# A change to a kernel

A Trainium2 kernel in Tile for eight cores. Each change is traced through the code before it is run; then its result is given, and at the end why.

## The inputs

From the reference program:

~~~python
kernel_name = 'mk_cond_seq_d1_seqx_r2_4a9d24'
~~~

The reference program's inputs, by name, type and shape, before any split over the cores:

~~~text
x: bfloat16 [2, 2048, 512]
cond_1024: bfloat16 [2, 512]
L0_cond_w_scale: bfloat16 [512, 512]
L0_cond_w_offset: bfloat16 [512, 512]
L0_cond_wq: bfloat16 [512, 512]
L0_cond_wk: bfloat16 [512, 512]
L0_cond_wv: bfloat16 [512, 512]
L0_cond_wo: bfloat16 [512, 512]
L0_cond_mlp_ln_scale: bfloat16 [512]
L0_cond_w1: bfloat16 [512, 2048]
L0_cond_w2: bfloat16 [2048, 512]
~~~

## The kernel

This version passes the check below. Parts that the changes do not touch are left out, as marked.

~~~python
import numpy as np
from concourse import mybir
import concourse.bass as bass
AF = mybir.ActivationFunctionType
OP = mybir.AluOpType
AX = mybir.AxisListType
f32 = mybir.dt.float32
bf16 = mybir.dt.bfloat16
f16 = mybir.dt.float16
L, D, NH, KD, MLP = 2048, 512, 16, 32, 2048
NT = L // 128
NCH = 4
SC = float(1.0 / np.sqrt(512.0))
SHIFT = 70.0
VS = 2.0 ** -10
EPS = 1e-5
GROUPS = [list(range(8))]
LAG = 3
LO, HI = 2.0 ** -112, 1e34
def input_shard_spec():
    return {}
def _rope_tables():
    inv = (10000.0 ** (-np.arange(0, KD, 2, dtype=np.float32) / KD)).astype(np.float32)
    ang = np.arange(L, dtype=np.float32)[:, None] * inv[None, :]
    c, s = np.cos(ang), np.sin(ang)
    cos = np.tile(np.repeat(c, 2, axis=1).T, (4, 1))
    sin = np.tile(np.stack([-s, s], axis=2).reshape(L, KD).T, (4, 1))
    tab = np.stack([cos, sin], axis=1).astype(np.float16)
    return np.ascontiguousarray(tab.reshape(128, 2, NCH, 512).transpose(2, 0, 1, 3))
def _exact_path(tc, ins, out, rope_dram, ident_dram, mask_dram):
# ... lines 31 to 37 left out
    ):
        ident = cp.tile([128, 128], f16, name="xident")
        nc.sync.dma_start(ident[:], ident_dram[:, :])
        identb = cp.tile([128, 128], bf16, name="xidentb")
        nc.vector.tensor_copy(identb[:], ident[:])
        mask = cp.tile([128, 4], f32, name="xmask")
        nc.sync.dma_start(mask[:], mask_dram[:, :])
        nhalf = cp.tile([128, 1], f32, name="xnhalf")
        nc.vector.memset(nhalf[:], -0.5)
        lnw = cp.tile([128, 4], bf16, name="xlnw")
        nc.sync.dma_start(lnw[:], ins["L0_cond_mlp_ln_scale"][:].rearrange("(k p) -> p k", p=128))
        hT = cp.tile([128, 4, L], f16, name="xhT")
        qk = [cp.tile([128, 4, L], f16, name=f"xqk{m}") for m in range(2)]
        Vx = cp.tile([128, NT, 512], bf16, name="xV")
        qm = cp.tile([128, L], f16, name="xqm")
        yall = hT[:].rearrange("p k l -> p (k l)").rearrange("p (t c) -> p t c", c=512)
        def stats(xin):
            st = wp.tile([128, 6], f32, name="xst", tag="xst")
            nc.vector.bn_stats(st[:], xin)
            mv = wp.tile([128, 2], f32, name="xmv", tag="xmv")
            nc.vector.bn_aggr(mv[:], st[:])
            ve = wp.tile([128, 1], f32, name="xve", tag="xve")
            nc.vector.tensor_scalar(ve[:], mv[:, 1:2], EPS, None, OP.add)
            rs = wp.tile([128, 1], f32, name="xrs", tag="xrs")
            nc.gpsimd.tensor_tensor(rs[:], ve[:], nhalf[:], OP.pow)
            return mv, rs
        def transposed(src, idt, dt, dst):
            tp = pp.tile([128, 4, 128], dt, name="xtp", tag="xb", bufs=2)
            for k in range(4):
                nc.tensor.transpose(tp[:, k, :], src[:, 128 * k:128 * k + 128], idt[:])
            nc.vector.tensor_copy(dst, tp[:])
        with tc.For_i(0, 2) as bb:
            xb = x[bass.ds(bb, 1), :, :].rearrange("o l d -> (o l) d")
            condT = wp.tile([128, 4], bf16, name="xcond", tag="xcond")
            nc.sync.dma_start(condT[:], cond[bass.ds(bb, 1), :].rearrange("o (k p) -> p (o k)", p=128))
            mods = []
            for nm in ("L0_cond_w_scale", "L0_cond_w_offset"):
                w = wp.tile([128, 4, 512], bf16, name="xwm", tag="xwm")
                nc.sync.dma_start(w[:], wv3(nm))
                ps = pp.tile([128, 512], f32, name="xps", tag="xa", bufs=2)
                cb_ = wp.tile([128, 4, 128], bf16, name="xcb", tag="xcb")
# ... lines 79 to 81 left out
                md = wp.tile([128, 512], f32, name="xmd", tag=f"xmd{len(mods)}", bufs=1)
                nc.vector.tensor_copy(md[:], ps[:])
                mods.append(md)
            with tc.For_i(0, NT) as t:
                xt = wp.tile([128, 512], bf16, name="xxt", tag="xxt")
                nc.sync.dma_start(xt[:], xb[bass.ds(t * 128, 128), :])
                mv, rs = stats(xt[:])
                h = wp.tile([128, 512], f32, name="xh", tag="xh")
                nc.vector.tensor_scalar(h[:], xt[:], mv[:, 0:1], rs[:], OP.subtract, OP.mult)
                nc.vector.tensor_tensor(h[:], h[:], mods[0][:], OP.mult)
                h16 = wp.tile([128, 512], f16, name="xh16", tag="xh16")
                nc.vector.tensor_tensor(h16[:], h[:], mods[1][:], OP.add)
                transposed(h16, ident, f16, hT[:, :, bass.ds(t * 128, 128)])
            for m, nm in enumerate(("L0_cond_wq", "L0_cond_wk")):
                w = wp.tile([128, 4, 512], bf16, name="xwm", tag="xwm")
                nc.sync.dma_start(w[:], wv3(nm))
                wB = wp.tile([128, 4, 512], bf16, name="xwB", tag="xwB", bufs=1)
# ... lines 99 to 101 left out
                with tc.For_i(0, NCH) as j:
                    rp = wp.tile([128, 2, 512], f16, name="xrp", tag="xrp")
                    nc.sync.dma_start(rp[:], rope_dram[bass.ds(j, 1), :, :, :].rearrange("o p a f -> (o p) a f"))
                    for cb in range(4):
                        ts = []
                        for i, ww in enumerate((w, wB)):
                            ps = pp.tile([128, 512], f32, name="xps", tag="xa", bufs=2)
                            for k in range(4):
                                nc.tensor.matmul(ps[:], ww[:, k, 128 * cb:128 * cb + 128], hT[:, k, bass.ds(j * 512, 512)], start=(k == 0), stop=(k == 3))
                            tt = wp.tile([128, 512], f32, name="xtt", tag=f"xtt{i}")
# ... lines 112 to 114 left out
            w = wp.tile([128, 4, 512], bf16, name="xwm", tag="xwm")
            nc.sync.dma_start(w[:], wv3("L0_cond_wv"))
            with tc.For_i(0, NT) as t:
                ps = pp.tile([128, 512], f32, name="xps", tag="xa", bufs=2)
# ... lines 119 to 121 left out
            with tc.For_i(0, 4) as cb:
                with tc.For_i(0, 4) as hh:
                    mk = wp.tile([128, 1], f32, name="xmk", tag="xmk")
                    nc.vector.tensor_copy(mk[:], mask[:, bass.ds(hh, 1)])
                    nc.vector.tensor_scalar(qm[:], qk[0][:, bass.ds(cb, 1), :].rearrange("p o l -> p (o l)"), mk[:], None, OP.mult)
                    with tc.For_i(0, NT) as qt:
                        S = pp.tile([128, L], f32, name="xS", tag="xS", bufs=1)
# ... lines 129 to 131 left out
                        mx = wp.tile([128, 1], f32, name="xmx", tag="xmx")
                        nc.vector.reduce_max(mx[:], S[:], axis=AX.X)
                        nm_ = wp.tile([128, 1], f32, name="xnm", tag="xnm")
                        nc.vector.tensor_scalar(nm_[:], mx[:], -SC, None, OP.mult)
                        P = wp.tile([128, L], bf16, name="xP", tag="xP")
                        sm = wp.tile([128, 1], f32, name="xsm", tag="xsm")
                        nc.scalar.activation(P[:], S[:], AF.Exp, bias=nm_[:], scale=SC, accum_out=sm[:])
                        PT = wp.tile([128, 16, 128], bf16, name="xPT", tag="xPT")
                        for q4 in range(4):
                            transposed(P[:, 512 * q4:512 * q4 + 512], identb, bf16, PT[:, 4 * q4:4 * q4 + 4, :])
                        yp = pp.tile([128, 512], f32, name="xps", tag="xa", bufs=2)
                        for kt in range(NT):
                            nc.tensor.matmul(yp[:, 0:32], PT[:, kt, :], Vx[:, kt, bass.ds(cb * 128 + hh * 32, 32)], start=(kt == 0), stop=(kt == NT - 1))
                        rc = wp.tile([128, 1], f32, name="xrc", tag="xrc")
# ... lines 146 to 148 left out
            wo = wp.tile([128, 4, 512], bf16, name="xwm", tag="xwm")
            nc.sync.dma_start(wo[:], wv3("L0_cond_wo"))
            w1 = cp.tile([128, 4, MLP], bf16, name="xw1")
            nc.sync.dma_start(w1[:], wv3("L0_cond_w1"))
            w2 = cp.tile([128, 16, 512], bf16, name="xw2")
            nc.sync.dma_start(w2[:], wv3("L0_cond_w2"))
            with tc.For_i(0, NT) as t:
                xt = wp.tile([128, 512], bf16, name="xxt", tag="xxt")
                nc.sync.dma_start(xt[:], xb[bass.ds(t * 128, 128), :])
                yT = wp.tile([128, 4, 128], f16, name="xyT", tag="xyT")
                transposed(yall[:, bass.ds(t, 1), :].rearrange("p o c -> p (o c)"), ident, f16, yT[:])
                ps = pp.tile([128, 512], f32, name="xps", tag="xa", bufs=2)
                for k in range(4):
                    nc.tensor.matmul(ps[:], yT[:, k, :], wo[:, k, :], start=(k == 0), stop=(k == 3))
                x1 = wp.tile([128, 512], f32, name="xx1", tag="xx1")
                nc.vector.tensor_tensor(x1[:], ps[:], xt[:], OP.add)
                mv, rs = stats(x1[:])
                h16 = wp.tile([128, 512], f16, name="xh16", tag="xh16")
                nc.vector.tensor_scalar(h16[:], x1[:], mv[:, 0:1], rs[:], OP.subtract, OP.mult)
                h2T = wp.tile([128, 4, 128], f16, name="xh2T", tag="xh2T")
                transposed(h16, ident, f16, h2T[:])
                nc.vector.tensor_tensor(h2T[:], h2T[:], lnw[:].unsqueeze(2).to_broadcast([128, 4, 128]), OP.mult)
                H = pp.tile([128, L], f32, name="xS", tag="xS", bufs=1)
# ... lines 172 to 174 left out
                G = wp.tile([128, 16, 128], f16, name="xG", tag="xG")
                nc.scalar.activation(G[:].rearrange("p a b -> p (a b)"), H[:], AF.Gelu_apprx_tanh)
                ps = pp.tile([128, 512], f32, name="xps", tag="xa", bufs=2)
                for m in range(16):
                    nc.tensor.matmul(ps[:], G[:, m, :], w2[:, m, :], start=(m == 0), stop=(m == 15))
                ot = wp.tile([128, 512], bf16, name="xot", tag="xot")
                nc.vector.tensor_tensor(ot[:], ps[:], x1[:], OP.add)
                nc.sync.dma_start(out[bass.ds(bb, 1), bass.ds(t * 128, 128), :].rearrange("o t d -> (o t) d"), ot[:])
def kernel(tc, ins, outs):
# ... lines 184 to 186 left out
    pid = nc.partition_id()
    b = pid // 4
    g = pid % 4
    rope_dram = nc.inline_tensor(_rope_tables(), name="rope_tab")
    ident_dram = nc.inline_tensor(np.eye(128, dtype=np.float16), name="ident16")
    mask_dram = nc.inline_tensor(np.kron(np.eye(4), np.ones((32, 1))).astype(np.float32), name="head_mask")
    with tc.sbuf_pool(name="flagp", bufs=1) as fp:
        bad = fp.tile([1, 1], mybir.dt.int32, name="bad")
# ... lines 195 to 198 left out
def _fast_path(tc, ins, out, rope_dram, ident_dram, pid, b, g, bad):
# ... lines 200 to 205 left out
    ):
        ident = cp.tile([128, 128], f16, name="ident")
        condT = cp.tile([128, 4], bf16, name="condT")
        wsc = cp.tile([128, 4, 512], bf16, name="wsc")
        wof = cp.tile([128, 4, 512], bf16, name="wof")
        wraw = cp.tile([128, 4, 3, 128], bf16, name="wraw")
        wpB = cp.tile([128, 4, 2, 128], bf16, name="wpB")
        WA = cp.tile([128, 4, 2, 128], f16, name="WA")
        WB = cp.tile([128, 4, 2, 128], f16, name="WB")
        WV = cp.tile([128, 4, 128], f16, name="WV")
        xT0 = cp.tile([128, 8, 1, 4, 64], f16, name="xT0")
        xT1 = cp.tile([128, 8, 1, 4, 64], f16, name="xT1")
        xT23 = cp.tile([128, 8, 2, 4, 64], f16, name="xT23")
        xT = [xT0[:, :, 0, :, :], xT1[:, :, 0, :, :], xT23[:, :, 0, :, :], xT23[:, :, 1, :, :]]
        rope = [cp.tile([128, 2, 512], f16, name=f"rope{j}") for j in range(4)]
        qT = [cp.tile([128, 2, 512], f16, name=f"qT{j}") for j in range(4)]
        kT = [cp.tile([128, 2, 512], f16, name=f"kT{j}") for j in range(4)]
        V = [cp.tile([128, 4, 4, 33], bf16, name=f"V{j}") for j in range(4)]
        wo = cp.tile([128, 4, 512], bf16, name="wo")
        w1 = cp.tile([128, 4, MLP], bf16, name="w1")
        w2 = cp.tile([128, 16, 512], bf16, name="w2")
        lnw = cp.tile([128, 4], bf16, name="lnw")
        xres0 = cp.tile([128, 512], bf16, name="xres0")
        xres13 = cp.tile([128, 3, 512], bf16, name="xres13")
        xres = [xres0[:]] + [xres13[:, j, :] for j in range(3)]
        nhalf = cp.tile([128, 4], f32, name="nhalf")
        sane = cp.tile([128, 8], f32, name="sane")
        ones = cp.tile([128, 1], f16, name="ones")
        mpad = [cp.tile([128, 2, 4, 128], f16, name=f"mpad{j}") for j in range(2)]
        mx = cp.tile([128, NCH, 2, 4, 2], f32, name="mx")
        xo = x[:, :, :].rearrange("b (c r t) d -> b c (r t) d", c=NCH, r=8)
        wr = lambda nm: ins[nm][:, bass.ds(g * 128, 128)].rearrange("(k p) c -> p k c", p=128)
        state = {}
        def open_exchange(dst):
            cm = tc.collective(replica_groups=GROUPS, shared_outs=[dst], sems=1)
            state["cm"] = (cm, cm.__enter__(), dst)
        def run_exchange(out_ap, in_ap, between=None, **kw):
            cm, cc, dst = state.pop("cm")
            inc = cc.remote_dma_broadcast_einops(out_ap, in_ap, remote_sem=cc.sems[0], **kw)
            if between is not None:
                between()
            cc.wait_inc(cc.sems[0], inc, acquire=[dst])
            cm.__exit__(None, None, None)
        ET = mybir.EngineType
        order = tc.manual_schedule(engines={ET.PE, ET.Activation, ET.DVE, ET.Pool, ET.SP})
        order.__enter__()
        open_exchange(xT0[:])
        nc.sync.dma_start(xres0[0:64, :], xo[0, 0, bass.ds(pid * 64, 64), :])
# ... lines 254 to 258 left out
        for bb in range(2):
# ... lines 260 to 262 left out
        def loads_late():
            nc.sync.dma_start(rope[0][:], rope_dram[0])
            nc.sync.dma_start(wraw[:, :, 2, :], wr("L0_cond_wv"))
            for j in range(1, 4):
                nc.sync.dma_start(rope[j][:], rope_dram[j])
        w2v = ins["L0_cond_w2"][:, :].rearrange("(k p) c -> p k c", p=128)
        def load_wo():
            nc.sync.dma_start(lnw[:], ins["L0_cond_mlp_ln_scale"][:].rearrange("(k p) -> p k", p=128))
            nc.sync.dma_start(wo[:], ins["L0_cond_wo"][:, :].rearrange("(k p) c -> p k c", p=128))
        def load_w1(k):
            nc.sync.dma_start(w1[:, k, :], ins["L0_cond_w1"][128 * k:128 * k + 128, :])
        def load_w2(k):
            nc.sync.dma_start(w2[:, 4 * k:4 * k + 4, :], w2v[:, 4 * k:4 * k + 4, :])
# ... lines 276 to 280 left out
        warm = wp.tile([128, 128], f16, name="warm", tag="warm", bufs=1)
# ... lines 282 to 285 left out
        def swap_pairs(m):
            for h in range(2):
                nc.gpsimd.tensor_copy(wpB[:, :, m, :].rearrange("p k (i h) -> p k i h", h=2)[:, :, :, h],
                                      wraw[:, :, m, :].rearrange("p k (i h) -> p k i h", h=2)[:, :, :, 1 - h])
        def consts_late():
            for j in range(4):
                nc.gpsimd.memset(V[j][:, :, :, 32:33], VS)
            for jj in range(2):
                nc.gpsimd.memset(mpad[jj][:].bitcast(f32), 0.0)
        def ln_stats(xin):
            st = wp.tile([128, 6], f32, name="st", tag="st", bufs=4)
            nc.vector.bn_stats(st[:], xin)
            mv = wp.tile([128, 2], f32, name="mv", tag="mv", bufs=4)
            nc.vector.bn_aggr(mv[:], st[:])
            ve = wp.tile([128, 1], f32, name="ve", tag="ve", bufs=4)
            nc.vector.tensor_scalar(ve[:], mv[:, 1:2], EPS, None, OP.add)
            rs = wp.tile([128, 1], f32, name="rs", tag="rs", bufs=4)
            nc.gpsimd.tensor_tensor(rs[:], ve[:], nhalf[:, 0:1], OP.pow)
            return mv, rs
        def ln_apply(xin, h2, mv, rs):
            nc.vector.tensor_scalar(h2, xin, mv[:, 0:1], rs[:], OP.subtract, OP.mult)
        def share_norm(c, mvrs):
            xh = wp.tile([128, 512], f16, name="xh", tag="xh", bufs=4)
            ln_apply(xres[c], xh[:], *mvrs)
            return xh
        def send_tile(n):
            return wp.tile([128, 2, 4, n, 4, 64], f16, name="send", tag=f"send{n}", bufs=3 - n)
        def share_fill(send, i, xh, bb, cpy):
            tp = pp.tile([128, 4, 64], f16, name="tp", tag="S", bufs=3)
            for k in range(4):
                nc.tensor.transpose(tp[:, k, :], xh[64 * bb:64 * bb + 64, 128 * k:128 * k + 128], ident[64 * bb:64 * bb + 64, 64 * bb:64 * bb + 64])
            cpy(send[:, bb, :, i, :, :], tp[:].unsqueeze(1).to_broadcast([128, 4, 4, 64]))
        def share_run(dst, send, between=None):
            run_exchange(dst[:].rearrange("p r c k t -> p r (c k t)"), send[:].rearrange("p b d c k t -> p (b d) (c k t)"),
                         between, rearrange="R p S f -> S p R f")
        def proj_mm(m, j, w, dst):
            for k in range(4):
                nc.tensor.matmul(dst, w[:, k, m, :], xT[j][:, :, k, :], start=(k == 0), stop=(k == 3))
        def rtiles():
            t1 = wp.tile([128, 512], f16, name="t1", tag="t1", bufs=3)
            t2 = wp.tile([128, 512], f16, name="t2", tag="t2", bufs=3)
            return t1, t2
        def rope_half(m, j, h, src, dst):
            nc.vector.scalar_tensor_tensor(dst[:], src, cc_[:, 2 * h + m:2 * h + m + 1], rope[j][:, h, :], OP.add, OP.mult)
        def pad_add(eng, dst, t1, t2, p):
            for jj in range(2):
                h = 2 * p + jj
                eng.tensor_tensor(dst[64 * jj:64 * jj + 32, p, :], t1[32 * h:32 * h + 32, :], t2[32 * h:32 * h + 32, :], OP.add)
        def pad_dma(eng, dst, t1, t2):
            r = wp.tile([128, 512], f16, name="rr", tag="rr", bufs=3)
            eng.tensor_tensor(r[:], t1[:], t2[:], OP.add)
            for h in range(4):
                nc.sync.dma_start(dst[64 * (h % 2):64 * (h % 2) + 32, h // 2, :], r[32 * h:32 * h + 32, :])
        def vproj_mm(j, tag="m", bufs=1):
            vp = pp.tile([128, 4, 4, 32], f32, name="vp", tag=tag, bufs=bufs)
            vproj_part(vp, j, range(4))
            return vp
        def vproj_part(vp, j, ts):
            for t in ts:
                for k in range(4):
                    for hh in range(2):
                        nc.tensor.matmul(vp[64 * hh:64 * hh + 64, t, :, :].rearrange("p a b -> p (a b)"), xT[j][:, 2 * t + hh, k, :], WV[:, k, :],
                                         start=(k == 0), stop=(k == 3))
        wps = pp.tile([128, 128], f32, name="wps", tag="m", bufs=1)
        def dummy(n):
            for i in range(n):
                nc.tensor.matmul(wps[:], warm[:], warm[:], start=True, stop=True)
        dummy(40)
        mrs = [ln_stats(xres[0])]
        swap_pairs(1)
        swap_pairs(0)
        xh = [share_norm(0, mrs[0])]
        snd = send_tile(1)
        share_fill(snd, 0, xh[0], 0, nc.scalar.copy)
        share_fill(snd, 0, xh[0], 1, nc.vector.tensor_copy)
        def mark():
            nc.gpsimd.memset(rope[0][0:1, 0, 0:1], 0.0)
        share_run(xT0, snd, mark)
        open_exchange(xT1[:])
        loads_late()
        dummy(38)
        modp = pp.tile([128, 8], f32, name="modp", tag="acc", bufs=1)
# ... lines 368 to 371 left out
        for j in range(1, 4):
            mrs.append(ln_stats(xres[j]))
        scl = cp.tile([128, 4], f32, name="scl")
        nc.vector.tensor_copy(scl[:], modp[:, 0:4])
        for k in range(4):
            nc.vector.tensor_scalar(WA[:, k, :, :], wraw[:, k, 0:2, :], scl[:, k:k + 1], None, OP.mult)
        for k in range(4):
            nc.scalar.activation(WB[:, k, :, :], wpB[:, k, :, :], AF.Copy, scale=scl[:, k:k + 1])
        dummy(14)
        modo = pp.tile([128, 8], f32, name="modo", tag="acc", bufs=1)
# ... lines 382 to 385 left out
        dummy(8)
        ofs = cp.tile([128, 4], f16, name="ofs")
        nc.vector.tensor_copy(ofs[:], modo[:, 0:4])
        for j in range(1, 4):
            xh.append(share_norm(j, mrs[j]))
        cps = pp.tile([128, 8], f32, name="cps", tag="acc", bufs=1)
        for m in range(4):
            for k in range(4):
                nc.tensor.matmul(cps[:, m:m + 1], (wraw, wpB)[m // 2][:, k, m % 2, :], ofs[:, k:k + 1], start=(k == 0), stop=(k == 3))
        cc_ = cp.tile([128, 4], f32, name="cc")
        nc.vector.tensor_copy(cc_[:], cps[:, 0:4])
        def rope_evac(m, A, B):
            a = wp.tile([128, 512], f16, name="ra", tag="ra", bufs=2)
            b_ = wp.tile([128, 512], f16, name="rb", tag="rb", bufs=2)
            nc.scalar.activation(a[:], A, AF.Identity, bias=cc_[:, m:m + 1])
            nc.scalar.activation(b_[:], B, AF.Identity, bias=cc_[:, 2 + m:3 + m])
            return a, b_
        snd = send_tile(1)
        share_fill(snd, 0, xh[1], 0, nc.scalar.copy)
        share_fill(snd, 0, xh[1], 1, nc.vector.tensor_copy)
        share_run(xT1, snd)
        open_exchange(xT23[:])
        dummy(8)
        kq = []
        Ss = []
        for m in (1, 0):
            S = pp.tile([128, 2, 512], f32, name="S", tag="S", bufs=3)
            proj_mm(m, 0, WA, S[:, 0, :])
            proj_mm(m, 0, WB, S[:, 1, :])
            Ss.append(S)
        for i, m in enumerate((1, 0)):
            S = Ss[i]
            ra, rb = rope_evac(m, S[:, 0, :], S[:, 1, :])
            t1, t2 = rtiles()
            nc.vector.tensor_tensor(t1[:], ra[:], rope[0][:, 0, :], OP.mult)
            nc.vector.tensor_tensor(t2[:], rb[:], rope[0][:, 1, :], OP.mult)
            kq.append((t1, t2))
            pad_add(nc.vector, (qT, kT)[m][0], t1, t2, 0)
# ... lines 424 to 426 left out
        def submax(c, p, t):
            qs = slice(128 * t, 128 * t + 128)
            S = pp.tile([128, 2, 512], f32, name="S", tag="S", bufs=3)
            for h in range(2):
                nc.tensor.matmul(S[:, h, :], qT[c][64 * h:64 * h + 64, p, qs], kT[0][64 * h:64 * h + 64, p, :], start=True, stop=True)
            nc.vector.reduce_max(mx[:, c, p, t, :], S[:], axis=AX.X)
        def max_col(c, p):
            nc.vector.tensor_scalar(mpad[c % 2][:, p, :, 32::64], mx[:, c, p, :, :], -1.0, -SHIFT / SC, OP.mult, OP.add)
        def max_add(c, p):
            tq = pp.tile([128, 4, 128], f16, name="tq", tag="m", bufs=1)
            for t in range(4):
                nc.tensor.transpose(tq[:, t, :], mpad[c % 2][:, p, t, :], ident[:])
            nc.vector.tensor_tensor(qT[c][:, p, :], qT[c][:, p, :], tq[:].rearrange("p a b -> p (a b)"), OP.add)
        submax(0, 0, 0)
        submax(0, 0, 1)
        snd = send_tile(2)
        share_fill(snd, 0, xh[2], 0, nc.scalar.copy)
        share_fill(snd, 0, xh[2], 1, nc.scalar.copy)
        AB1 = pp.tile([128, 2, 512], f32, name="AB1", tag="S", bufs=3)
        A1, B1 = AB1[:, 0, :], AB1[:, 1, :]
        proj_mm(1, 1, WA, A1)
        submax(0, 0, 2)
        share_fill(snd, 1, xh[3], 0, nc.scalar.copy)
        share_fill(snd, 1, xh[3], 1, nc.scalar.copy)
        share_run(xT23, snd)
        recv0 = wp.tile([128, 8, 64], f16, name="recv", tag="recv", bufs=2)
        state["recv", 0] = recv0
        open_exchange(recv0[:])
        proj_mm(1, 1, WB, B1)
        ra, rb = rope_evac(1, A1, B1)
        submax(0, 0, 3)
        k1t = rtiles()
        nc.gpsimd.tensor_tensor(k1t[0][:], ra[:], rope[1][:, 0, :], OP.mult)
        nc.gpsimd.tensor_tensor(k1t[1][:], rb[:], rope[1][:, 1, :], OP.mult)
        vp = vproj_mm(0)
        nc.scalar.activation(V[0][:, :, :, 0:32], vp[:], AF.Copy, scale=VS)
        vp1 = vproj_mm(1, "acc", 1)
        max_col(0, 0)
        max_add(0, 0)
        nc.vector.tensor_scalar(V[1][:, :, :, 0:32], vp1[:], VS, None, OP.mult)
        pad_add(nc.vector, kT[1], *k1t, 0)
        def k_mm(j):
            A = pp.tile([128, 512], f32, name="A", tag="m", bufs=1)
            B = pp.tile([128, 512], f32, name="B", tag="m", bufs=1)
            proj_mm(1, j, WA, A[:])
            proj_mm(1, j, WB, B[:])
            ra, rb = rope_evac(1, A[:], B[:])
            t1, t2 = rtiles()
            nc.gpsimd.tensor_tensor(t1[:], ra[:], rope[j][:, 0, :], OP.mult)
            nc.gpsimd.tensor_tensor(t2[:], rb[:], rope[j][:, 1, :], OP.mult)
            pad_dma(nc.gpsimd, kT[j], t1, t2)
        def v_part(j, ts):
            if 0 in ts:
                state["vp", j] = pp.tile([128, 4, 4, 32], f32, name="vp", tag="m", bufs=1)
            vproj_part(state["vp", j], j, ts)
            if 3 in ts:
                nc.vector.tensor_scalar(V[j][:, :, :, 0:32], state["vp", j][:], VS, None, OP.mult)
        def q_half(c, h, m=0):
            if h == 0:
                state["qA", c] = pp.tile([128, 512], f32, name="A", tag="m", bufs=1)
            A = state["qA", c]
# ... lines 488 to 491 left out
            qa = wp.tile([128, 512], f16, name="qa", tag="qa", bufs=2)
            qb = wp.tile([128, 512], f16, name="qb", tag="qb", bufs=2)
# ... lines 494 to 496 left out
            state["qk"[m], c] = (qa, qb)
        def q_rope(c):
            qa, qb = state["q", c]
            t1, t2 = rtiles()
            nc.vector.tensor_tensor(t1[:], qa[:], rope[c][:, 0, :], OP.mult)
            nc.vector.tensor_tensor(t2[:], qb[:], rope[c][:, 1, :], OP.mult)
            pad_dma(nc.vector, qT[c], t1, t2)
        def k_rope(j):
            qa, qb = state["k", j]
            t1, t2 = rtiles()
            nc.vector.tensor_tensor(t1[:], qa[:], rope[j][:, 0, :], OP.mult)
            nc.vector.tensor_tensor(t2[:], qb[:], rope[j][:, 1, :], OP.mult)
            pad_add(nc.vector, kT[j], t1, t2, 0)
            pad_add(nc.gpsimd, kT[j], t1, t2, 1)
        steps = [(c, p, kt) for c in range(NCH) for p in range(2) for kt in range(NT)]
        hooks = [[] for _ in range(len(steps) + 1)]
        def at(i, fn, *a):
            hooks[i].append((fn, a))
        def pv(i):
            c, p, kt = steps[i]
            P = state.pop(("P", i))
            if kt == 0:
                state["acc"] = pp.tile([128, 4, 2, 33], f32, name="acc", tag="acc", bufs=1)
            acc = state["acc"]
            for qt in range(4):
                for h in range(2):
                    nc.tensor.matmul(acc[:, qt, h, :], P[:, h, 128 * qt:128 * qt + 128], V[kt // 4][:, kt % 4, 2 * p + h, :],
                                     start=(kt == 0 and qt == 0 and h == 0), stop=(kt == NT - 1), skip_group_check=True)
            if kt == NT - 1:
                finish_pair(c, p, acc)
        def finish_pair(c, p, acc):
            if p == 0:
                state["yb"] = wp.tile([128, 4, 128], f16, name="yb", tag="yb", bufs=2)
            yb = state["yb"]
            a0 = wp.tile([128, 8, 33], f32, name="a0", tag="a0", bufs=2)
            nc.vector.tensor_copy(a0[:], acc[:].rearrange("p a b c -> p (a b) c"))
            rc = wp.tile([128, 8], f32, name="rc", tag="rc", bufs=2)
# ... lines 534 to 539 left out
        def exchange(c):
            yb = state["yb"]
            ty = pp.tile([128, 4, 128], f16, name="ty", tag="m", bufs=1)
            for qt in range(4):
                nc.tensor.transpose(ty[:, qt, :], yb[:, qt, :], ident[:])
            if c < NCH - 1:
                ys = wp.tile([128, 8, 64], f16, name="ys", tag="ys", bufs=2)
            else:
                ys = wp.tile([128, 8, 72], f16, name="ysl", tag="ysl", bufs=1)
# ... lines 549 to 551 left out
            if c < NCH - 1:
                state["every", c] = wp.tile([128, 8, 512], bf16, name="every", tag="every", bufs=2)
                open_exchange(state["every", c][:])
            else:
                state["every", c] = wp.tile([128, 2, 8, 256], bf16, name="every", tag="every", bufs=2)
                open_exchange(state["every", c][:, 0, :, :])
        def m_wo(c, gs=range(4)):
            recv = state["recv", c]
            if 0 in gs:
                state["xp", c] = pp.tile([128, 512], f32, name="xp", tag="m", bufs=1)
# ... lines 562 to 567 left out
            x1 = wp.tile([128, 512], f32, name="x1", tag="x1", bufs=2)
# ... lines 569 to 571 left out
        def m_ln(c):
            h2 = wp.tile([128, 512], f16, name="h2", tag="h2", bufs=2)
            ln_apply(state["x1", c][:], h2[:], *state["ln", c])
            state["h2", c] = h2
        def m_tr(c):
            h2 = state["h2", c]
            th = pp.tile([128, 4, 128], f16, name="th", tag="m", bufs=1)
            for k in range(4):
                nc.tensor.transpose(th[:, k, :], h2[:, 128 * k:128 * k + 128], ident[:])
            hT = wp.tile([128, 4, 128], f16, name="hT", tag="hT", bufs=2)
            nc.vector.tensor_tensor(hT[:], th[:], lnw[:].unsqueeze(2).to_broadcast([128, 4, 128]), OP.mult)
            state["hT", c] = hT
            state["G", c] = wp.tile([128, 16, 128], f16, name="G", tag="G", bufs=2)
        def m_w1(c, m4, ms, last=False):
            hT = state["hT", c]
            if 0 in ms:
                state["hp", c, m4] = pp.tile([128, 512], f32, name="hp", tag="m", bufs=1)
# ... lines 589 to 599 left out
            hb = wp.tile([128, 512], f16, name="hb", tag="hb", bufs=3)
            nc.vector.tensor_copy(hb[:], hp[:])
            sq = wp.tile([128, 512], f16, name="sq", tag="sq", bufs=3)
# ... lines 603 to 606 left out
        def m_gelu(c, m4):
            hb, sq = state["hb", c, m4]
            nc.scalar.activation(sq[:], sq[:], AF.Tanh, scale=float(np.sqrt(2.0 / np.pi)))
            nc.vector.scalar_tensor_tensor(state["G", c][:, 4 * m4:4 * m4 + 4, :].rearrange("p a b -> p (a b)"), sq[:], 1.0, hb[:], OP.add, OP.mult)
        def m_w2(c, m8):
            if m8 == 0:
                state["op", c] = pp.tile([128, 512], f32, name="op", tag="m", bufs=1)
            op = state["op", c]
            for m in range(2 * m8, 2 * m8 + 2):
                nc.tensor.matmul(op[:], state["G", c][:, m, :], w2[:, m, :], start=(m == 0), stop=(m == 15))
        def m_out(c):
            ot = wp.tile([128, 512], bf16, name="ot", tag="ot", bufs=2)
            nc.vector.scalar_tensor_tensor(ot[:], state["op", c][:], 0.5, state["x1", c][:], OP.mult, OP.add)
            every = state["every", c]
            run_exchange(every[:], ot[:], repeat="R p f -> S p R f")
            if c + 1 < NCH - 1:
                state["recv", c + 1] = wp.tile([128, 8, 64], f16, name="recv", tag="recv", bufs=2)
            else:
                state["recv", c + 1] = wp.tile([128, 8, 72], f16, name="recvl", tag="recvl", bufs=1)
            open_exchange(state["recv", c + 1][:])
        def m_store(c):
            every = state["every", c]
            for bb in range(2):
                nc.sync.dma_start(out[bb, 512 * c:512 * c + 512, :].rearrange("(r t) d -> t r d", r=8), every[64 * bb:64 * bb + 64, :, :])
        def check_rows(recv):
            low = wp.tile([128, 1], f32, name="low", tag="low", bufs=1)
            nc.vector.tensor_reduce(low[:], recv[:, :, 64:72], AX.XY, OP.min)
            off = wp.tile([128, 1], f16, name="off", tag="off", bufs=1)
            nc.vector.tensor_scalar(off[:], low[:], -1.0, 1.0, OP.mult, OP.add)
            fps = pp.tile([1, 8], f32, name="fps", tag="S", bufs=3)
            nc.tensor.matmul(fps[:, 0:1], off[:], ones[:], start=True, stop=True)
            nc.vector.tensor_copy(bad[:], fps[:, 0:1])
        def m_last(c):
            for half in range(2):
                cs = slice(256 * half, 256 * half + 256)
                op = pp.tile([128, 256], f32, name="oph", tag="m", bufs=1)
                for m in range(16):
                    nc.tensor.matmul(op[:], state["G", c][:, m, :], w2[:, m, cs], start=(m == 0), stop=(m == 15))
                ot = wp.tile([128, 256], bf16, name="oth", tag="oth", bufs=2)
# ... lines 646 to 652 left out
        def k_part(j, h, ks):
            if 0 in ks:
                state["kA", j] = pp.tile([128, 2, 512], f32, name="S", tag="S", bufs=3) if h == 0 else state["kA", j]
            A = state["kA", j][:, h, :]
            for k in ks:
                nc.tensor.matmul(A, (WA, WB)[h][:, k, 1, :], xT[j][:, :, k, :], start=(k == 0), stop=(k == 3))
# ... lines 659 to 667 left out
        def vbias():
            cvp = pp.tile([128, 8], f32, name="cvp", tag="m", bufs=1)
            for k in range(4):
                nc.tensor.matmul(cvp[:, 0:1], wraw[:, k, 2, :], ofs[:, k:k + 1], start=(k == 0), stop=(k == 3))
            nc.vector.tensor_copy(cv[:], cvp[:, 0:1])
        def pad1():
            pad_add(nc.vector, kT[0], *kq[0], 1)
            pad_add(nc.vector, qT[0], *kq[1], 1)
            pad_add(nc.gpsimd, kT[1], *k1t, 1)
        cv = cp.tile([128, 1], f32, name="cv")
# ... lines 678 to 680 left out
        A01, A23 = (0, 1), (2, 3)
# ... lines 682 to 684 left out
        at(2, k_part, 2, 1, A01)
        at(3, k_part, 2, 1, A23)
        at(4, q_half, 3, 0, 1)
        at(5, q_half, 3, 1, 1)
        at(7, v_part, 2, A01)
        at(8, v_part, 2, A23)
        at(9, k_rope, 3)
        at(11, v_part, 3, A01)
        at(12, v_part, 3, A23)
        at(17, vbias)
# ... lines 695 to 698 left out
        subs = [((0, 1), (6, 9, 10, 13), 13, 14), ((1, 0), (23, 24, 25, 26), 26, 28), ((1, 1), (28, 29, 30, 31), 31, 38)]
# ... lines 700 to 708 left out
        at(15, q_half, 1, 0)
        at(16, q_half, 1, 1)
        at(19, q_rope, 1)
# ... lines 712 to 735 left out
        for i, (c, p, kt) in enumerate(steps):
            S = pp.tile([128, 2, 512], f32, name="S", tag="S", bufs=3)
# ... lines 738 to 740 left out
            P = wp.tile([128, 2, 512], bf16, name="P", tag="P", bufs=5)
# ... lines 742 to 752 left out
        wtail = pp.tile([128, 512], f32, name="wtail", tag="S", bufs=3)
        def warm_pe(n):
            for i in range(n):
                nc.tensor.matmul(wtail[:], warm[:], w2[:, 0, :], start=True, stop=True)
# ... lines 757 to 772 left out
~~~

## The check

Each version is built for the chip and then run in the instruction-level simulator with its race detector on. The run must end, and the outputs must be finite and agree with the reference within bounds. A version can fail by a data race, a semaphore race, a deadlock, NaN or inf, wrong values, a read of memory that it has not written, or a refusal by the build. The simulator fills memory that was never written with NaN and refuses most reads of bytes that still belong to an earlier tile. Tile gives a tile its slot at its first write; tiles of one tag take their slots in the order in which the code first writes them, while other ready work may be reordered; a deadlock over slots is found when the kernel is built.

## Change 1, to the kernel above

~~~diff
--- before.py
+++ after.py
@@ -211,12 +211,12 @@
         wraw = cp.tile([128, 4, 3, 128], bf16, name="wraw")
         wpB = cp.tile([128, 4, 2, 128], bf16, name="wpB")
         WA = cp.tile([128, 4, 2, 128], f16, name="WA")
-        WB = cp.tile([128, 4, 2, 128], f16, name="WB")
+        WB = cp.tile([128, 4, 1, 128], f16, name="WB")
+        WP = [cp.tile([128, 4, 2, 128], f16, name=f"WP{h}") for h in range(2)]
         WV = cp.tile([128, 4, 128], f16, name="WV")
         xT0 = cp.tile([128, 8, 1, 4, 64], f16, name="xT0")
-        xT1 = cp.tile([128, 8, 1, 4, 64], f16, name="xT1")
-        xT23 = cp.tile([128, 8, 2, 4, 64], f16, name="xT23")
-        xT = [xT0[:, :, 0, :, :], xT1[:, :, 0, :, :], xT23[:, :, 0, :, :], xT23[:, :, 1, :, :]]
+        xT13 = cp.tile([128, 8, 3, 4, 64], f16, name="xT13")
+        xT = [xT0[:, :, 0, :, :]] + [xT13[:, :, j, :, :] for j in range(3)]
         rope = [cp.tile([128, 2, 512], f16, name=f"rope{j}") for j in range(4)]
         qT = [cp.tile([128, 2, 512], f16, name=f"qT{j}") for j in range(4)]
         kT = [cp.tile([128, 2, 512], f16, name=f"kT{j}") for j in range(4)]
@@ -249,7 +249,8 @@
         ET = mybir.EngineType
         order = tc.manual_schedule(engines={ET.PE, ET.Activation, ET.DVE, ET.Pool, ET.SP})
         order.__enter__()
-        open_exchange(xT0[:])
+        xcm = tc.collective(replica_groups=GROUPS, shared_outs=[xT0[:], xT13[:]], sems=2)
+        xcc = xcm.__enter__()
         nc.sync.dma_start(xres0[0:64, :], xo[0, 0, bass.ds(pid * 64, 64), :])
         nc.scalar.dma_start(xres0[64:128, :], xo[1, 0, bass.ds(pid * 64, 64), :])
         nc.sync.dma_start(wraw[:, :, 1, :], wr("L0_cond_wk"))
@@ -309,15 +310,17 @@
             ln_apply(xres[c], xh[:], *mvrs)
             return xh
         def send_tile(n):
-            return wp.tile([128, 2, 4, n, 4, 64], f16, name="send", tag=f"send{n}", bufs=3 - n)
-        def share_fill(send, i, xh, bb, cpy):
-            tp = pp.tile([128, 4, 64], f16, name="tp", tag="S", bufs=3)
-            for k in range(4):
-                nc.tensor.transpose(tp[:, k, :], xh[64 * bb:64 * bb + 64, 128 * k:128 * k + 128], ident[64 * bb:64 * bb + 64, 64 * bb:64 * bb + 64])
-            cpy(send[:, bb, :, i, :, :], tp[:].unsqueeze(1).to_broadcast([128, 4, 4, 64]))
-        def share_run(dst, send, between=None):
-            run_exchange(dst[:].rearrange("p r c k t -> p r (c k t)"), send[:].rearrange("p b d c k t -> p (b d) (c k t)"),
-                         between, rearrange="R p S f -> S p R f")
+            return wp.tile([128, 2, 4, n, 4, 64], f16, name="send", tag=f"send{n}", bufs=1)
+        tps = pp.tile([128, 8, 4, 64], f16, name="tps", tag="S", bufs=3)
+        def share_tr(c, xh):
+            for bb in range(2):
+                for k in range(4):
+                    nc.tensor.transpose(tps[:, 2 * c + bb, k, :], xh[64 * bb:64 * bb + 64, 128 * k:128 * k + 128], ident[64 * bb:64 * bb + 64, 64 * bb:64 * bb + 64])
+        def share_cp(send, i, c, bb, cpy):
+            cpy(send[:, bb, :, i, :, :], tps[:, 2 * c + bb, :, :].unsqueeze(1).to_broadcast([128, 4, 4, 64]))
+        def share_trigger(i, dst, send):
+            return xcc.remote_dma_broadcast_einops(dst[:].rearrange("p r c k t -> p r (c k t)"), send[:].rearrange("p b d c k t -> p (b d) (c k t)"),
+                                                   remote_sem=xcc.sems[i], rearrange="R p S f -> S p R f")
         def proj_mm(m, j, w, dst):
             for k in range(4):
                 nc.tensor.matmul(dst, w[:, k, m, :], xT[j][:, :, k, :], start=(k == 0), stop=(k == 3))
@@ -332,7 +335,7 @@
                 h = 2 * p + jj
                 eng.tensor_tensor(dst[64 * jj:64 * jj + 32, p, :], t1[32 * h:32 * h + 32, :], t2[32 * h:32 * h + 32, :], OP.add)
         def pad_dma(eng, dst, t1, t2):
-            r = wp.tile([128, 512], f16, name="rr", tag="rr", bufs=3)
+            r = wp.tile([128, 512], f16, name="rr", tag="rr", bufs=2)
             eng.tensor_tensor(r[:], t1[:], t2[:], OP.add)
             for h in range(4):
                 nc.sync.dma_start(dst[64 * (h % 2):64 * (h % 2) + 32, h // 2, :], r[32 * h:32 * h + 32, :])
@@ -351,79 +354,95 @@
             for i in range(n):
                 nc.tensor.matmul(wps[:], warm[:], warm[:], start=True, stop=True)
         dummy(40)
+        act_cp, dve_cp = nc.scalar.copy, nc.vector.tensor_copy
         mrs = [ln_stats(xres[0])]
         swap_pairs(1)
         swap_pairs(0)
         xh = [share_norm(0, mrs[0])]
-        snd = send_tile(1)
-        share_fill(snd, 0, xh[0], 0, nc.scalar.copy)
-        share_fill(snd, 0, xh[0], 1, nc.vector.tensor_copy)
-        def mark():
-            nc.gpsimd.memset(rope[0][0:1, 0, 0:1], 0.0)
-        share_run(xT0, snd, mark)
-        open_exchange(xT1[:])
+        snd0, snd13 = send_tile(1), send_tile(3)
+        share_tr(0, xh[0])
+        share_cp(snd0, 0, 0, 0, act_cp)
+        share_cp(snd0, 0, 0, 1, dve_cp)
+        inc0 = share_trigger(0, xT0, snd0)
+        nc.gpsimd.memset(rope[0][0:1, 0, 0:1], 0.0)
         loads_late()
-        dummy(38)
+        mrs += [ln_stats(xres[1]), ln_stats(xres[2])]
+        dummy(34)
+        xh.append(share_norm(1, mrs[1]))
         modp = pp.tile([128, 8], f32, name="modp", tag="acc", bufs=1)
         for dc in range(4):
             for kc in range(4):
                 nc.tensor.matmul(modp[:, dc:dc + 1], wsc[:, kc, dc * 128:dc * 128 + 128],
                                  condT[:, kc:kc + 1], start=(kc == 0), stop=(kc == 3))
-        for j in range(1, 4):
-            mrs.append(ln_stats(xres[j]))
+        share_tr(1, xh[1])
+        mrs.append(ln_stats(xres[3]))
+        xh.append(share_norm(2, mrs[2]))
         scl = cp.tile([128, 4], f32, name="scl")
         nc.vector.tensor_copy(scl[:], modp[:, 0:4])
-        for k in range(4):
-            nc.vector.tensor_scalar(WA[:, k, :, :], wraw[:, k, 0:2, :], scl[:, k:k + 1], None, OP.mult)
-        for k in range(4):
-            nc.scalar.activation(WB[:, k, :, :], wpB[:, k, :, :], AF.Copy, scale=scl[:, k:k + 1])
-        dummy(14)
+        for h in range(2):
+            for k in range(4):
+                nc.vector.tensor_scalar(WP[h][:, k, :, :].rearrange("q p (m c) -> q m p c", m=2),
+                                        (wraw[:, k, 0:2, :], wpB[:, k, :, :])[h].rearrange("q m (p c) -> q m p c", p=2), scl[:, k:k + 1], None, OP.mult)
+        share_cp(snd13, 0, 1, 0, act_cp)
+        share_cp(snd13, 0, 1, 1, act_cp)
+        dummy(4)
         modo = pp.tile([128, 8], f32, name="modo", tag="acc", bufs=1)
         for dc in range(4):
             for kc in range(4):
                 nc.tensor.matmul(modo[:, dc:dc + 1], wof[:, kc, dc * 128:dc * 128 + 128],
                                  condT[:, kc:kc + 1], start=(kc == 0), stop=(kc == 3))
-        dummy(8)
         ofs = cp.tile([128, 4], f16, name="ofs")
         nc.vector.tensor_copy(ofs[:], modo[:, 0:4])
-        for j in range(1, 4):
-            xh.append(share_norm(j, mrs[j]))
+        xh.append(share_norm(3, mrs[3]))
+        share_tr(2, xh[2])
+        share_tr(3, xh[3])
+        share_cp(snd13, 1, 2, 0, act_cp)
+        share_cp(snd13, 1, 2, 1, act_cp)
         cps = pp.tile([128, 8], f32, name="cps", tag="acc", bufs=1)
         for m in range(4):
             for k in range(4):
                 nc.tensor.matmul(cps[:, m:m + 1], (wraw, wpB)[m // 2][:, k, m % 2, :], ofs[:, k:k + 1], start=(k == 0), stop=(k == 3))
-        cc_ = cp.tile([128, 4], f32, name="cc")
-        nc.vector.tensor_copy(cc_[:], cps[:, 0:4])
+        cc_ = cp.tile([128, 8], f32, name="cc")
+        share_cp(snd13, 2, 3, 0, dve_cp)
+        share_cp(snd13, 2, 3, 1, act_cp)
+        nc.vector.tensor_copy(cc_[:, 0:4], cps[:, 0:4])
+        for p in range(2):
+            for m in range(2):
+                nc.vector.tensor_copy(cc_[64 * m:64 * m + 64, 4 + 2 * p:6 + 2 * p], cps[64 * p:64 * p + 64, m:4:2])
+        for k in range(4):
+            nc.vector.tensor_scalar(WB[:, k, 0, :], wpB[:, k, 1, :], scl[:, k:k + 1], None, OP.mult)
+            nc.vector.tensor_scalar(WA[:, k, 1, :], wraw[:, k, 1, :], scl[:, k:k + 1], None, OP.mult)
+        inc13 = share_trigger(1, xT13, snd13)
+        xcc.wait_inc(xcc.sems[0], inc0, acquire=[xT0[:]])
+        dummy(8)
         def rope_evac(m, A, B):
             a = wp.tile([128, 512], f16, name="ra", tag="ra", bufs=2)
             b_ = wp.tile([128, 512], f16, name="rb", tag="rb", bufs=2)
             nc.scalar.activation(a[:], A, AF.Identity, bias=cc_[:, m:m + 1])
             nc.scalar.activation(b_[:], B, AF.Identity, bias=cc_[:, 2 + m:3 + m])
             return a, b_
-        snd = send_tile(1)
-        share_fill(snd, 0, xh[1], 0, nc.scalar.copy)
-        share_fill(snd, 0, xh[1], 1, nc.vector.tensor_copy)
-        share_run(xT1, snd)
-        open_exchange(xT23[:])
-        dummy(8)
-        kq = []
-        Ss = []
-        for m in (1, 0):
-            S = pp.tile([128, 2, 512], f32, name="S", tag="S", bufs=3)
-            proj_mm(m, 0, WA, S[:, 0, :])
-            proj_mm(m, 0, WB, S[:, 1, :])
-            Ss.append(S)
-        for i, m in enumerate((1, 0)):
-            S = Ss[i]
-            ra, rb = rope_evac(m, S[:, 0, :], S[:, 1, :])
-            t1, t2 = rtiles()
-            nc.vector.tensor_tensor(t1[:], ra[:], rope[0][:, 0, :], OP.mult)
-            nc.vector.tensor_tensor(t2[:], rb[:], rope[0][:, 1, :], OP.mult)
-            kq.append((t1, t2))
-            pad_add(nc.vector, (qT, kT)[m][0], t1, t2, 0)
+        def pair_mm(S, p, h):
+            for k in range(4):
+                nc.tensor.matmul(S[:, h, :], WP[h][:, k, p, :], xT[0][:, :, k, :], start=(k == 0), stop=(k == 3))
+        def pair_pad(p, t1, t2):
+            for m in range(2):
+                for jj in range(2):
+                    src_ = slice(64 * m + 32 * jj, 64 * m + 32 * jj + 32)
+                    nc.vector.tensor_tensor((qT, kT)[m][0][64 * jj:64 * jj + 32, p, :], t1[src_, :], t2[src_, :], OP.add)
+        S0 = pp.tile([128, 2, 512], f32, name="S", tag="S", bufs=3)
+        pair_mm(S0, 0, 0)
+        pair_mm(S0, 0, 1)
+        ra = wp.tile([128, 512], f16, name="ra", tag="ra", bufs=2)
+        nc.scalar.activation(ra[:], S0[:, 0, :], AF.Identity, bias=cc_[:, 4:5])
+        t1, t2 = rtiles()
+        nc.vector.tensor_tensor(t1[:], ra[:], rope[0][:, 0, :], OP.mult)
+        nc.vector.scalar_tensor_tensor(t2[:], S0[:, 1, :], cc_[:, 5:6], rope[0][:, 1, :], OP.add, OP.mult)
+        pair_pad(0, t1, t2)
         consts_late()
         for k in range(4):
             nc.gpsimd.tensor_scalar(WV[:, k, :], wraw[:, k, 2, :], scl[:, k:k + 1], None, OP.mult)
+        for k in range(4):
+            nc.gpsimd.tensor_scalar(WA[:, k, 0, :], wraw[:, k, 0, :], scl[:, k:k + 1], None, OP.mult)
         def submax(c, p, t):
             qs = slice(128 * t, 128 * t + 128)
             S = pp.tile([128, 2, 512], f32, name="S", tag="S", bufs=3)
@@ -437,33 +456,37 @@
             for t in range(4):
                 nc.tensor.transpose(tq[:, t, :], mpad[c % 2][:, p, t, :], ident[:])
             nc.vector.tensor_tensor(qT[c][:, p, :], qT[c][:, p, :], tq[:].rearrange("p a b -> p (a b)"), OP.add)
+        dummy(8)
         submax(0, 0, 0)
         submax(0, 0, 1)
-        snd = send_tile(2)
-        share_fill(snd, 0, xh[2], 0, nc.scalar.copy)
-        share_fill(snd, 0, xh[2], 1, nc.scalar.copy)
-        AB1 = pp.tile([128, 2, 512], f32, name="AB1", tag="S", bufs=3)
-        A1, B1 = AB1[:, 0, :], AB1[:, 1, :]
-        proj_mm(1, 1, WA, A1)
+        S1 = pp.tile([128, 2, 512], f32, name="S", tag="S", bufs=3)
+        pair_mm(S1, 1, 0)
         submax(0, 0, 2)
-        share_fill(snd, 1, xh[3], 0, nc.scalar.copy)
-        share_fill(snd, 1, xh[3], 1, nc.scalar.copy)
-        share_run(xT23, snd)
+        pair_mm(S1, 1, 1)
+        p1a = wp.tile([128, 512], f16, name="ra", tag="ra", bufs=2)
+        p1b = wp.tile([128, 512], f16, name="rb", tag="rb", bufs=2)
+        nc.scalar.activation(p1a[:], S1[:, 0, :], AF.Identity, bias=cc_[:, 6:7])
+        nc.scalar.activation(p1b[:], S1[:, 1, :], AF.Identity, bias=cc_[:, 7:8])
+        p1t = rtiles()
+        nc.gpsimd.tensor_tensor(p1t[0][:], p1a[:], rope[0][:, 0, :], OP.mult)
+        nc.gpsimd.tensor_tensor(p1t[1][:], p1b[:], rope[0][:, 1, :], OP.mult)
+        submax(0, 0, 3)
+        xcc.wait_inc(xcc.sems[1], inc13, acquire=[xT13[:]])
+        xcm.__exit__(None, None, None)
         recv0 = wp.tile([128, 8, 64], f16, name="recv", tag="recv", bufs=2)
         state["recv", 0] = recv0
         open_exchange(recv0[:])
-        proj_mm(1, 1, WB, B1)
-        ra, rb = rope_evac(1, A1, B1)
-        submax(0, 0, 3)
-        k1t = rtiles()
-        nc.gpsimd.tensor_tensor(k1t[0][:], ra[:], rope[1][:, 0, :], OP.mult)
-        nc.gpsimd.tensor_tensor(k1t[1][:], rb[:], rope[1][:, 1, :], OP.mult)
-        vp = vproj_mm(0)
-        nc.scalar.activation(V[0][:, :, :, 0:32], vp[:], AF.Copy, scale=VS)
-        vp1 = vproj_mm(1, "acc", 1)
+        vp0 = vproj_mm(0, "acc", 1)
+        nc.scalar.activation(V[0][:, :, :, 0:32], vp0[:], AF.Copy, scale=VS)
+        AB1 = pp.tile([128, 2, 512], f32, name="AB1", tag="S", bufs=3)
+        proj_mm(1, 1, WA, AB1[:, 0, :])
+        proj_mm(0, 1, WB, AB1[:, 1, :])
+        ra, rb = rope_evac(1, AB1[:, 0, :], AB1[:, 1, :])
         max_col(0, 0)
         max_add(0, 0)
-        nc.vector.tensor_scalar(V[1][:, :, :, 0:32], vp1[:], VS, None, OP.mult)
+        k1t = rtiles()
+        nc.vector.tensor_tensor(k1t[0][:], ra[:], rope[1][:, 0, :], OP.mult)
+        nc.vector.tensor_tensor(k1t[1][:], rb[:], rope[1][:, 1, :], OP.mult)
         pad_add(nc.vector, kT[1], *k1t, 0)
         def k_mm(j):
             A = pp.tile([128, 512], f32, name="A", tag="m", bufs=1)
@@ -599,7 +622,7 @@
                 return
             hb = wp.tile([128, 512], f16, name="hb", tag="hb", bufs=3)
             nc.vector.tensor_copy(hb[:], hp[:])
-            sq = wp.tile([128, 512], f16, name="sq", tag="sq", bufs=3)
+            sq = wp.tile([128, 512], f16, name="sq", tag="sq", bufs=2)
             nc.gpsimd.tensor_tensor(sq[:], hb[:], hb[:], OP.mult)
             nc.gpsimd.tensor_scalar(sq[:], sq[:], 0.044715, 1.0, OP.mult, OP.add)
             nc.gpsimd.tensor_tensor(sq[:], sq[:], hb[:], OP.mult)
@@ -655,7 +678,7 @@
                 state["kA", j] = pp.tile([128, 2, 512], f32, name="S", tag="S", bufs=3) if h == 0 else state["kA", j]
             A = state["kA", j][:, h, :]
             for k in ks:
-                nc.tensor.matmul(A, (WA, WB)[h][:, k, 1, :], xT[j][:, :, k, :], start=(k == 0), stop=(k == 3))
+                nc.tensor.matmul(A, (WA[:, k, 1, :], WB[:, k, 0, :])[h], xT[j][:, :, k, :], start=(k == 0), stop=(k == 3))
             if 3 not in ks:
                 return
             if h == 0:
@@ -671,8 +694,7 @@
                 nc.tensor.matmul(cvp[:, 0:1], wraw[:, k, 2, :], ofs[:, k:k + 1], start=(k == 0), stop=(k == 3))
             nc.vector.tensor_copy(cv[:], cvp[:, 0:1])
         def pad1():
-            pad_add(nc.vector, kT[0], *kq[0], 1)
-            pad_add(nc.vector, qT[0], *kq[1], 1)
+            pair_pad(1, *p1t)
             pad_add(nc.gpsimd, kT[1], *k1t, 1)
         cv = cp.tile([128, 1], f32, name="cv")
         order.__exit__(None, None, None)
@@ -682,21 +704,23 @@
         at(0, k_part, 2, 0, A01)
         at(1, k_part, 2, 0, A23)
         at(1, pad1)
+        at(4, v_part, 1, A01)
+        at(5, v_part, 1, A23)
         at(2, k_part, 2, 1, A01)
         at(3, k_part, 2, 1, A23)
-        at(4, q_half, 3, 0, 1)
-        at(5, q_half, 3, 1, 1)
-        at(7, v_part, 2, A01)
-        at(8, v_part, 2, A23)
-        at(9, k_rope, 3)
-        at(11, v_part, 3, A01)
-        at(12, v_part, 3, A23)
-        at(17, vbias)
+        at(6, q_half, 3, 0, 1)
+        at(7, q_half, 3, 1, 1)
+        at(9, v_part, 2, A01)
+        at(10, v_part, 2, A23)
+        at(11, k_rope, 3)
+        at(13, v_part, 3, A01)
+        at(14, v_part, 3, A23)
+        at(22, vbias)
         at(20, load_wo)
         for k in range(4):
             at(22 + 2 * k, load_w1, k)
             at(36 + 3 * k, load_w2, k)
-        subs = [((0, 1), (6, 9, 10, 13), 13, 14), ((1, 0), (23, 24, 25, 26), 26, 28), ((1, 1), (28, 29, 30, 31), 31, 38)]
+        subs = [((0, 1), (8, 10, 11, 12), 12, 15), ((1, 0), (24, 25, 26, 27), 27, 29), ((1, 1), (28, 29, 30, 31), 31, 38)]
         for c in (2, 3):
             o = 32 * c - 32
             subs += [((c, 0), (o + 12, o + 13, o + 16, o + 19), o + 19, o + 25), ((c, 1), (o + 22, o + 35, o + 37, o + 38), o + 38, o + 43)]
@@ -706,9 +730,9 @@
                 at(o + 2, q_half, c + 1, 0)
                 at(o + 3, q_half, c + 1, 1)
                 at(o + 7, q_rope, c + 1)
-        at(15, q_half, 1, 0)
-        at(16, q_half, 1, 1)
-        at(19, q_rope, 1)
+        at(16, q_half, 1, 0)
+        at(17, q_half, 1, 1)
+        at(20, q_rope, 1)
         for (c, p), ts, tc_, ta in subs:
             for t in range(4):
                 at(ts[t], submax, c, p, t)
~~~

### Trace

1. The diff, hunk by hunk.
- Tiles: `WB` shrinks to [128,4,1,128]; two new `WP[h]` of [128,4,2,128] f16; `xT1` and `xT23` merge into `xT13`.
- One collective `xcm` with `sems=2` covers `xT0` and `xT13`.
- `send` tags get `bufs=1`; the per-call PSUM tile `tp` becomes one tile `tps` [128,8,4,64] f16, tag "S"; `share_tr`, `share_cp` and `share_trigger` replace `share_fill` and `share_run`.
- Tag "rr" goes from 3 slots to 2.
- Prologue reordered; `WP`, `WB`, `WA` filled anew; `cc_` grows to 8 columns; `pair_mm` and `pair_pad` project chunk 0 by head pair.
- `S1`, `p1a`, `p1b`, `p1t` added; wait on `sems[1]`; `vp0` moves to tag "acc"; `vp1` removed.
- Tag "sq" goes from 3 slots to 2.
- `k_part` reads `WB[:, k, 0, :]`.
- `pad1` calls `pair_pad(1, *p1t)`.
- Hooks move; `v_part` for chunk 1 at steps 4 and 5; `vbias` at 22.
- q hooks for chunk 1 move to 16, 17, 20.

2. Size of `tps`. 8·4·64 elements of 2 bytes are 4096 bytes per partition, two 2 KiB banks, equal to the [128,2,512] f32 tiles already on tag "S". The slot does not grow. Each index of dim 1 holds 4·64·2 = 512 bytes, so indices 0–3 lie in the first bank and 4–7 in the second.

3. Writers of `tps`. The line is `nc.tensor.transpose(tps[:, 2 * c + bb, k, :], xh[64 * bb:64 * bb + 64, ...], ident[64 * bb:64 * bb + 64, ...])`.
- c=0, bb=0: operands start at partition 0, output bytes 0–511, first bank, all 128 partitions.
- c=0, bb=1: operands start at partition 64, output bytes 512–1023, first bank, all 128 partitions.
- c=1: bytes 1024–2047, first bank. c=2 and c=3: bytes 2048–4095, second bank, the same pairing.

The Trainium skill, "TensorE: Matmul & The Clock Gate", states that the row tile follows the operands' start partition and that matmuls on distinct row groups run concurrently, starting a few nanoseconds apart. So bb=0 and bb=1 are different row tiles of 64 rows.

Does anything separate (bb=0, k=3) from (bb=1, k=0)? They are neighbours on TensorE inside `share_tr`. Both read the same `xh`, finished by one `ln_apply`, and `ident`. Their outputs are disjoint bytes, so no data dependency joins them. The `share_cp` reads come only after all eight transposes. Tile gives two TensorE instructions queue order only.

The Trainium skill, "PSUM — Partial Sum Buffer", states that different row tiles may not access one bank at the same time, that software must synchronise them, and that two such writes of one tiling mode to one bank and quadrant raise the collision error. The removed `tp = pp.tile([128, 4, 64], f16, name="tp", tag="S", bufs=3)` gave each `bb` its own tile and so its own bank; that separation left with the block. The finding is a bank conflict between row tiles in `share_tr(0, xh[0])`, repeated for c = 1, 2, 3.

4. Readers of `tps`. `share_cp(snd0, 0, 0, 0, act_cp)` and `share_cp(snd0, 0, 0, 1, dve_cp)` read one bank from two engines, and `share_tr(1, ...)` writes it later. These are pairs of different engines inside one tile, which Tile's bank tracking serialises. Indices 0–7 are each written by `share_tr(c)` before the matching `share_cp`.

5. Slots on "S" (3). First writes run `tps`, `S0`, submax 0, submax 1, `S1`, submax 2, submax 3, `AB1`. Submax 1 needs a free slot: the last read of `tps` is `share_cp(snd13, 2, 3, 1, act_cp)`, earlier in code. `S1` stays live across submax 2 and is released by the activations into `p1a` and `p1b`. At most three are held, with no cycle.

6. Slots on "acc", "m", "t1"/"t2". On "acc", `modp`, `modo`, `cps`, `vp0` are each read before the next is written. On "m", the last prologue `dummy(8)` precedes `tq` in `max_add(0, 0)`. Hooks then give `vp` at 4–5, `qA` at 6–7, `vp` at 9–10 and 13–14, `tq` at 15, `qA` at 16–17, `cvp` at 22, `tq` at 29, none overlapping among the printed hooks. On "t1"/"t2", two pairs (`p1t`, `k1t`) live until `pad1`, where three did before.

7. Values in `WP` and `cc_`. `WP[h][:, k, p, :]` holds columns (m, c) taken from source columns 64p + c of matrix m. The output of `pair_mm` therefore has q of pair p on partitions 0–63 and k on 64–127. The bias copy takes `cps[64 * p:64 * p + 64, m:4:2]`: for m=0 columns 0 and 2 (plain q, swapped q), for m=1 columns 1 and 3. It lands in `cc_[64 * m:..., 4 + 2 * p:6 + 2 * p]`, so p=0 fills columns 4, 5 and p=1 fills 6, 7, as `cc_[:, 4:5]` to `cc_[:, 7:8]` expect. The rope tables are tiled four times over 32 partitions, so they fit the new layout. In `pair_pad` both inputs use `src_`, one start partition, and the destination is 64·jj, as in `pad_add`. The arithmetic agrees with the earlier form.

8. `WA` and `WB`. `WA[:, k, 1, :]` and `WB[:, k, 0, :]` (swapped k) are written before `proj_mm(1, 1, WA, ...)` and `proj_mm(0, 1, WB, ...)`, whose index 0 is in range. `WA[:, k, 0, :]` is written by GpSimd from SBUF operands. The lines of `q_half` that choose the weights are left out. `k_mm` would index `WB[:, k, 1, :]`, but no printed line calls it.

9. Exchanges. `inc0` on `sems[0]` is awaited with `acquire=[xT0[:]]` before `pair_mm(S0, 0, 0)`. `inc13` on `sems[1]` is awaited before the first read of `xT[1]`. Each semaphore has one transfer and one wait, and each send tile is filled completely before its trigger. On two shared outputs in one collective the Trainium skill does not say.

10. Space and smaller pools. Send tiles were 2·4096 + 8192 = 16384 bytes and are now 4096 + 12288 = 16384. `WP` adds 4096; `WB`, "rr" and "sq" each return 1024. Growth is about 1 KiB, and the total cannot be formed. "rr" tiles are written and read within one `pad_dma`; `sq` release depends on the `m_gelu` hooks, which are left out.

11. Moved hooks. `V[1]` is complete at step 5 and first read by `pv(4)`, which `LAG = 3` suggests comes near step 7; the loop lines that call `pv` are left out. `V[2]` is done at 10 for `pv(8)`, `V[3]` at 14 for `pv(12)`. `k_rope` for chunk 3 at 11 precedes kt=12, and `max_add(0, 1)` at 15 precedes step 16. The reader of `cv` is in left-out lines.

12. Weighing. Step 3 is the only fault the printed lines establish. It does not depend on the schedule, because the two row tiles are adjacent on TensorE with nothing between them, and in the run it comes at the first exchange. The forecast is that the run stops with a PSUM bank conflict on `tps` in `share_tr(0, xh[0])`; a refusal of the same pair at build time is the lesser possibility.

Verdict before the run: it fails with a data race (chance of passing: 17 in 100).

### Result

The version failed with a data race.

~~~text
concourse.bass_interp.WorkerRaceCondition: Worker process crashed during simulation: 1 (exit code 1), 2 (exit code 1), 3 (exit code 1), 4 (exit code 1), 5 (exit code 1), 6 (exit code 1), 7 (exit code 1), 8 (exit code 1)
Worker 1 raised bass_rust.PsumBankConflict: PSUM bank conflict (core 0): PE WRITE(tps_183) and the earlier PE WRITE(tps_183) both use PSUM bank 0, partitions 0-31, and nothing orders them: the earlier instruction is PE instruction #88 and engine PE is only synchronized with PE instructions through #0. PSUM collision: two Tensor Engine matmuls from different row tiles (stationary operands at SBUF partitions 0 and 64, tiling mode 64x128) write the same PSUM bank quadrant (partitions 0-127 and 0-127) without ordering. The PE array runs different row tiles of one tiling mode concurrently; on trn2  [cut]
Prior Instruction I-244 :  PE Matmult out=[dt.float16@tps_183_set+192:[[2048, 128], [1, 64]]] in=[dt.float16@ident_114_set:[[128, 64], [1, 64]], dt.float16@xh_237_set+384:[[512, 64], [1, 128]]] start_tensor_calc=True stop_tensor_calc=True is_transpose=True tile_size=(64, 128) tile_position=(0, 0) ldweights=False  layer=timed_kernel
Current Instruction I-245 :  PE Matmult out=[dt.float16@tps_183_set+256:[[2048, 128], [1, 64]]] in=[dt.float16@ident_114_set+8256:[[128, 64], [1, 64]], dt.float16@xh_237_set+32768:[[512, 64], [1, 128]]] start_tensor_calc=True stop_tensor_calc=True is_transpose=True tile_size=(64, 128) tile_position=(64, 0) ldweights=False  layer=timed_kernel
Prior Instruction Traceback:
File "kernel.py", line 195, in kernel
_fast_path(tc, ins, out, rope_dram, ident_dram, pid, b, g, bad)
File "kernel.py", line 363, in _fast_path
share_tr(0, xh[0])
File "kernel.py", line 318, in share_tr
nc.tensor.transpose(tps[:, 2 * c + bb, k, :], xh[64 * bb:64 
~~~

## Trying a fix

Step 3 found this. I-244 (offset +192, `tile_position=(0, 0)`) is `bb=0, k=3`; I-245 (+256, `(64, 0)`) is `bb=1, k=0`; both use PSUM bank 0. A repair must give each `bb` its own bank of `tps`: index `4 * bb + c`.

~~~diff
--- before.py
+++ after.py
@@ -316,7 +316,7 @@
             for bb in range(2):
                 for k in range(4):
-                    nc.tensor.transpose(tps[:, 2 * c + bb, k, :], xh[64 * bb:64 * bb + 64, 128 * k:128 * k + 128], ident[64 * bb:64 * bb + 64, 64 * bb:64 * bb + 64])
+                    nc.tensor.transpose(tps[:, 4 * bb + c, k, :], xh[64 * bb:64 * bb + 64, 128 * k:128 * k + 128], ident[64 * bb:64 * bb + 64, 64 * bb:64 * bb + 64])
         def share_cp(send, i, c, bb, cpy):
-            cpy(send[:, bb, :, i, :, :], tps[:, 2 * c + bb, :, :].unsqueeze(1).to_broadcast([128, 4, 4, 64]))
+            cpy(send[:, bb, :, i, :, :], tps[:, 4 * bb + c, :, :].unsqueeze(1).to_broadcast([128, 4, 4, 64]))
         def share_trigger(i, dst, send):
             return xcc.remote_dma_broadcast_einops(dst[:].rearrange("p r c k t -> p r (c k t)"), send[:].rearrange("p b d c k t -> p (b d) (c k t)"),
~~~

Indices 0 to 3 now hold `bb=0` and fill the first 2 KiB bank; 4 to 7 hold `bb=1` and fill the second, for all four `c`. No bank sees two row tiles, the copies read the same new indices, and the tile keeps its size. The first fault may have hidden others: the collective with two semaphores or the left-out lines of `q_half`. These weigh moderately; a pass is likelier. Chance of passing: 76 in 100.

The patched version passed the check.

The run confirms the patch: `share_tr` and `share_cp` use the same new index, and the change's merged `tps` and two-semaphore collective stay. It cures the fault without a wait between the two row tiles. It does put chunk 2 into banks that chunk 1 uses, so Tile's bank tracking makes `share_tr(2, xh[2])` wait for chunk 1's copies, which the old index did not. "A repair must give each `bb` its own bank" is too strong: a wait between the two row tiles would also serve. It was not run on a chip.

## Why change 1 failed

The deciding rule, given in step 3, is that TensorE writes from different row tiles of one tiling mode must not reach one bank and quadrant unordered; queue order is not enough. Before the change, each `share_fill` call had its own `tp`, and two live tiles never share a bank. A chip would meet the fault too: the PSUM page named in step 3 reports error 1004 for such pairs at four or more fp32 columns, and each write here spans 128 bytes, the width of 32 fp32 columns.

The trace in hindsight. Step 3 decided it, with the bank split of step 2.

The build did not refuse the pair, which settles the alternative in step 12. The trace named no second fault. Steps 6, 8, 10 and 11 rested partly on left-out lines (hooks, `q_half`, the pool total, the `pv` loop), and step 9 left two shared outputs in one collective open. The patched version keeps all of these unchanged and passes, so they are settled as far as the check goes.

To carry over. When separate PSUM tiles are merged into one, work out the bank of each slice, and check that matmuls or transposes of one tiling mode whose operands start at different partitions (different row tiles) never write the same bank and quadrant unordered.
